# A change to a kernel

A Trainium2 kernel in raw Bass for eight cores. Each change is traced through the code before it is run; then its result is given, and at the end why.

## The inputs

From the reference program:

~~~python
kernel_name = 'mk_dlrm_tower_d1_rec_r8_9814b5'
~~~

The reference program's inputs, by name, type and shape, before any split over the cores:

~~~text
dense_ctx: float32 [2048, 16]
ids: int32 [2048, 40]
tbl_0: float32 [12500, 32]
tbl_1: float32 [1250, 32]
tbl_2: float32 [1000, 32]
tbl_3: float32 [12500, 32]
tbl_4: float32 [125000, 32]
tbl_5: float32 [125000, 32]
tbl_6: float32 [1000, 32]
tbl_7: float32 [125000, 32]
tbl_8: float32 [1250, 32]
tbl_9: float32 [1000, 32]
tbl_10: float32 [12500, 32]
tbl_11: float32 [1250, 32]
tbl_12: float32 [125000, 32]
tbl_13: float32 [12500, 32]
tbl_14: float32 [1250, 32]
tbl_15: float32 [1000, 32]
tbl_16: float32 [12500, 32]
tbl_17: float32 [12500, 32]
tbl_18: float32 [125000, 32]
tbl_19: float32 [12500, 32]
tbl_20: float32 [125000, 32]
tbl_21: float32 [1000, 32]
tbl_22: float32 [1000, 32]
tbl_23: float32 [1000, 32]
tbl_24: float32 [12500, 32]
tbl_25: float32 [12500, 32]
tbl_26: float32 [12500, 32]
tbl_27: float32 [1250, 32]
tbl_28: float32 [1000, 32]
tbl_29: float32 [1000, 32]
tbl_30: float32 [1000, 32]
tbl_31: float32 [12500, 32]
tbl_32: float32 [1000, 32]
tbl_33: float32 [1250, 32]
tbl_34: float32 [12500, 32]
tbl_35: float32 [1000, 32]
tbl_36: float32 [1000, 32]
tbl_37: float32 [1250, 32]
tbl_38: float32 [1000, 32]
tbl_39: float32 [12500, 32]
W_top1: float32 [796, 512]
b_top1: float32 [512]
W_top2: float32 [512, 256]
b_top2: float32 [256]
W_top3: float32 [256, 1]
L0_rec_W: float32 [780, 32, 32]
~~~

## The kernel

This version passes the check below.

~~~python
from contextlib import ExitStack
import numpy as np
import concourse.bass as bass
from concourse import mybir
from concourse.alu_op_type import AluOpType as ALU
F32 = mybir.dt.float32
I32 = mybir.dt.int32
ACT = mybir.ActivationFunctionType
CORES = 8
P = 128
FIELDS = 40
DIM = 32
PER = P // DIM
GROUPS = FIELDS // PER
BATCH = 2048
ROWS = BATCH // CORES
BT = ROWS // P
DENSE = 16
H1, H2 = 512, 256
M1, M2 = H1 // P, H2 // P
SMALL = (2, 6, 9, 15, 21, 22, 23, 28, 29, 30, 32, 35)
HOT = len(SMALL)
HOT_ROWS, LOW, LOW_BITS = 1000, 8, 3
HIGH = HOT_ROWS // LOW
HALVES = LOW * DIM // P
HOT_GROUPS = HOT // PER
KIND = "HHGHGGGGGG"
HOT_AT = [n for n in range(GROUPS) if KIND[n] == "H"]
COLD_AT = [n for n in range(GROUPS) if KIND[n] == "G"]
COLD = tuple(f for f in range(FIELDS) if f not in SMALL)
ORDER = [0] * FIELDS
for _i, _n in enumerate(HOT_AT):
    ORDER[PER * _n:PER * (_n + 1)] = SMALL[PER * _i:PER * (_i + 1)]
for _i, _n in enumerate(COLD_AT):
    ORDER[PER * _n:PER * (_n + 1)] = COLD[PER * _i:PER * (_i + 1)]
DIAGONAL = (((0, (1, 2)), (2, (3,)), (3, (0,))), ((1, (2, 3)),))
TILES = 4
def all_units():
    halves = [(n, h) for n in range(GROUPS) for h in range(n)]
    at = [[] for _ in range(GROUPS)]
    waiting = []
    for n in range(GROUPS):
        waiting += [(m, h) for m, h in halves if m == n]
        while len(waiting) > 1:
            two = sorted((waiting.pop(0), waiting.pop(0)), key=lambda x: x[1])
            at[n] += [("quad", two, 0), ("quad", two, 1)]
        if n % 2:
            at[n].append(("diagonal", n - 1))
    for half in waiting:
        at[GROUPS - 1].append(("half", half))
    return at
UNITS_AT = all_units()
UNIT_LIST = [u for us in UNITS_AT for u in us]
UNITS = len(UNIT_LIST)
TWO_BLOCKS = 2 * P // (TILES * PER)
LAST = UNITS // TWO_BLOCKS * TWO_BLOCKS
ZBLOCKS = 2 * (UNITS // TWO_BLOCKS) + 1
ZDENSE = (UNITS - LAST) * PER
SELS = P // (4 * PER)
assert UNITS - LAST == 2
def z_place(u, j):
    if u >= LAST:
        return ZBLOCKS - 1, DIM * j + PER * (u - LAST)
    r = u % TWO_BLOCKS
    return 2 * (u // TWO_BLOCKS) + j % 2, DIM * (2 * (r % 2) + j // 2) + PER * (r // 2)
FIRST_COL = []
_cols = 0
for _u in UNIT_LIST:
    if _u[0] == "quad":
        FIRST_COL.append(_cols if _u[2] == 0 else FIRST_COL[-1])
        _cols += 2 * P if _u[2] == 1 else 0
    else:
        FIRST_COL.append(_cols)
        _cols += TILES * P
W_COLS = _cols
PIECES = 5
def end_col(u):
    return FIRST_COL[u] + (2 if UNIT_LIST[u][0] == "quad" else TILES) * P
def tile_pairs(u):
    unit, out = UNIT_LIST[u], []
    for j in range(TILES):
        i, k = divmod(j, 2)
        if unit[0] == "quad":
            n, h = unit[1][k]
            q = 2 * unit[2] + i
            out.append((FIRST_COL[u] + P * k, [(q, PER * n + q, h, range(PER))]))
        elif unit[0] == "half":
            n, h = unit[1]
            out.append((FIRST_COL[u] + P * j, [(j, PER * n + j, h, range(PER))]))
        else:
            n = unit[1] + i
            out.append((FIRST_COL[u] + P * j, [(q, PER * n + q, n, places) for q, places in DIAGONAL[k]]))
    return out
def last_group(u):
    unit = UNIT_LIST[u]
    if unit[0] == "quad":
        return max(n for n, _ in unit[1])
    return unit[1][0] if unit[0] == "half" else unit[1] + 1
PIECE_ENDS = []
for _p in range(PIECES):
    _want = W_COLS * (_p + 1) // PIECES
    PIECE_ENDS.append(min((end_col(u) for u in range(UNITS) if end_col(u) >= _want), default=W_COLS))
PIECE_ENDS[-1] = W_COLS
PIECE_OF = [min(p for p in range(PIECES) if PIECE_ENDS[p] >= end_col(u)) for u in range(UNITS)]
T_RING = 3
PROD_RING = 6
WARM = 8
LATE = (2, 3)
def steps():
    order = [("warm",), ("one_hot", 0), ("one_hot", 1)]
    slots = []
    products = []
    waiting = []
    layer1 = []
    def slot(*what):
        slots.append(what)
        if what[0] in ("hot", "unit"):
            products.append(what)
        return len(slots) - 1
    def drain_two():
        u = waiting.pop(0)
        waiting.pop(0)
        order.append(("drain_units", u))
        if (u + 2) % TWO_BLOCKS == 0 or u + 2 == UNITS:
            blocks = sorted({z_place(u, j)[0] for j in range(TILES)})
            order.append(("zout", blocks))
            layer1.extend([("rest",)] + [("layer1", k, m) for k in blocks for m in range(M1) if m not in LATE])
    def piece_of_layer1():
        if layer1:
            order.append(layer1.pop(0))
    unit = 0
    for n in range(GROUPS):
        if KIND[n] == "H":
            g = HOT_AT.index(n)
            for half in range(HALVES):
                order.append(("fill_hot", slot("hot", g, half)))
            s = slot("turn", n)
            for half in range(HALVES):
                order.append(("drain_hot", s, g, half))
            order.append(("out", s, n))
            if g + 2 < HOT_GROUPS:
                order.append(("one_hot", g + 2))
        else:
            s = slot("turn", n)
            order += [("turn", s, n), ("out", s, n)]
        if n + 1 < GROUPS and KIND[n + 1] == "H" and n < 1:
            continue
        ready = [u for m in range(n + 1) for u in range(UNITS) if u >= unit and UNIT_LIST[u] in UNITS_AT[m]]
        while ready:
            if UNIT_LIST[ready[0]][0] == "quad":
                two = [ready.pop(0), ready.pop(0)]
                order.append(("fill_two", [slot("unit", u) for u in two], two))
            else:
                two = [ready.pop(0)]
                order.append(("fill_one", slot("unit", two[0]), two[0]))
            unit += len(two)
            while len(waiting) > 1:
                drain_two()
            piece_of_layer1()
            piece_of_layer1()
            waiting.extend(two)
    while len(waiting) > 1:
        drain_two()
    order += [x for x in layer1 if x != ("rest",)]
    late = slot("layer1")
    before_last = next(i for i, x in enumerate(order) if x == ("zout", [ZBLOCKS - 1])) - 1
    order[before_last:before_last] = [("late_layer1", late, k, m) for k in range(ZBLOCKS - 1) for m in LATE]
    order += [("late_layer1", late, ZBLOCKS - 1, m) for m in LATE]
    order.append(("layers23", slot("layer2"), slot("layer3")))
    return order, slots, products
ORDERED, SLOTS, PRODUCTS = steps()
PRODUCT_OF = {what: i for i, what in enumerate(PRODUCTS)}
PRODUCT_SLOT = [SLOTS.index(what) for what in PRODUCTS]
DRAINS = [x for x in ORDERED if x[0] in ("drain_hot", "drain_units")]
DRAIN_OF = {}
for _i, _x in enumerate(DRAINS):
    if _x[0] == "drain_hot":
        DRAIN_OF[PRODUCT_OF["hot", _x[2], _x[3]]] = _i
    else:
        DRAIN_OF[PRODUCT_OF["unit", _x[1]]] = DRAIN_OF[PRODUCT_OF["unit", _x[1] + 1]] = _i
DRAIN_OF_UNITS = {x[1]: i for i, x in enumerate(DRAINS) if x[0] == "drain_units"}
DRAIN_NUMBER = {x[1:]: i for i, x in enumerate(DRAINS)}
ZOUTS = [x[1] for x in ORDERED if x[0] == "zout"]
ZOUT_OF = {k: i for i, ks in enumerate(ZOUTS) for k in ks}
assert [x[2] for x in ORDERED if x[0] == "out"] == list(range(GROUPS))
assert [x for x in ORDERED if x[0] in ("drain_hot", "drain_units")] == DRAINS
def tower(nc, ids, hot_ids, consts, hot_tables, dense_t, place, tables, weights, w1, w2, out):
    with ExitStack() as ctx:
        def sb(name, shape, dt=F32):
            return ctx.enter_context(nc.sbuf_tensor(name, shape, dt))
        def ps(name, shape):
            return ctx.enter_context(nc.psum_tensor(name, shape, F32))
        def sem(name):
            return ctx.enter_context(nc.semaphore(name))
        idx = sb("idx", [P, BT, FIELDS], I32)
        hot_idx = sb("hot_idx", [P, HOT_GROUPS, PER * ROWS], I32)
        low = sb("low", [P, HOT_GROUPS, PER * ROWS], I32)
        high = sb("high", [P, 2, PER * ROWS], I32)
        one_hots = sb("one_hots", [P, 2, PER, ROWS])
        consts_sb = sb("consts_sb", [P, CONSTS])
        table = sb("table", [P, HOT, LOW * DIM])
        gathered = sb("gathered", [P, len(COLD_AT), BT, P])
        emb = sb("emb", [P, GROUPS, ROWS])
        w_sb = sb("w_sb", [P, W_COLS])
        prod = sb("prod", [P, PROD_RING, TILES, ROWS])
        z = sb("z", [P, ZBLOCKS, ROWS])
        dense = sb("dense", [DENSE, ROWS])
        place_sb = sb("place_sb", [DENSE, DIM])
        w1_sb = sb("w1_sb", [P, ZBLOCKS, H1])
        w2_sb = sb("w2_sb", [P, M1, H2])
        h1 = sb("h1", [P, M1, ROWS])
        h2 = sb("h2", [P, M2, ROWS])
        y = sb("y_sb", [1, ROWS])
        blank = sb("blank", [P, ROWS])
        blank2 = sb("blank2", [P, 1])
        ident = consts_sb[:, IDENT:IDENT + P]
        sel = consts_sb[:, SEL:SEL + SELS * DIM].rearrange("p (r m) -> p r m", r=SELS)
        fold = consts_sb[:, FOLD:FOLD + DIM]
        row_number = consts_sb[:, ROW:ROW + 1]
        low_number = consts_sb[:, LOWS:LOWS + HALVES]
        b1_sb = consts_sb[:, B1:B1 + M1]
        b2_sb = consts_sb[:, B2:B2 + M2]
        w3_sb = consts_sb[:, W3:W3 + M2]
        t_ps = ps("t_ps", [P, T_RING, TILES, ROWS])
        h1_ps = ps("h1_ps", [P, M1 - len(LATE), ROWS])
        z_ps = ps("z_ps", [P, 2, ROWS])
        idx_loaded = sem("idx_loaded")
        hot_loaded = [sem(f"hot_loaded{g}") for g in range(HOT_GROUPS)]
        consts_loaded = sem("consts_loaded")
        table_loaded = [sem(f"table_loaded{g}") for g in range(HOT_GROUPS)]
        dense_loaded = sem("dense_loaded")
        w_loaded = [sem(f"w_loaded{p}") for p in range(PIECES)]
        w1_loaded = sem("w1_loaded")
        w2_loaded = sem("w2_loaded")
        gather_done = [sem(f"gather_done{i}") for i in range(len(COLD_AT))]
        blank_ready = sem("blank_ready")
        low_ready = sem("low_ready")
        high_ready = sem("high_ready")
        hot_ready = sem("hot_ready")
        t_ready = sem("t_ready")
        p_ready = sem("p_ready")
        drained = sem("drained")
        turned = sem("turned")
        emb_ready = sem("emb_ready")
        z_out = sem("z_out")
        h1_ready = sem("h1_ready")
        a1_ready = sem("a1_ready")
        h2_ready = sem("h2_ready")
        a2_ready = sem("a2_ready")
        y_ready = sem("y_ready")
        y_copied = sem("y_copied")
        y_stored = sem("y_stored")
        block = ctx.enter_context(nc.Block())
        @block.sync
        def _(sp):
            def load_hot(g):
                own = slice(PER * g, PER * (g + 1))
                sp.dma_start(hot_idx[:, g, :], hot_ids[g:g + 1, :].broadcast_to([P, PER * ROWS])).then_inc(hot_loaded[g], 16)
                if g == 0:
                    sp.dma_start(consts_sb[:, :], consts).then_inc(consts_loaded, 16)
                sp.dma_start(table[:, own, :], hot_tables[:, own, :]).then_inc(table_loaded[g], 16)
            def load_weights(p):
                first = PIECE_ENDS[p - 1] if p else 0
                sp.dma_start(w_sb[:, first:PIECE_ENDS[p]], weights[:, first:PIECE_ENDS[p]]).then_inc(w_loaded[p], 16)
            sp.dma_start(idx[:, :, :], ids).then_inc(idx_loaded, 16)
            load_hot(0)
            load_hot(1)
            load_weights(0)
            load_hot(2)
            for p in range(1, PIECES):
                load_weights(p)
                if p == 2:
                    sp.dma_start(w1_sb[:, :, :], w1).then_inc(w1_loaded, 16)
            sp.dma_start(w2_sb[:, :, :], w2).then_inc(w2_loaded, 16)
            sp.dma_start(dense[:, :], dense_t).then_inc(dense_loaded, 16)
            sp.dma_start(place_sb[:, :], place).then_inc(dense_loaded, 16)
        @block.gpsimd
        def _(pool):
            pool.wait_ge(idx_loaded, 16)
            for i, n in enumerate(COLD_AT):
                for q in range(PER):
                    k = PER * n + q
                    for t in range(BT):
                        nc.gpsimd.indirect_dma_start(
                            gathered[:, i, t, DIM * q:DIM * (q + 1)], None, tables[ORDER[k]],
                            bass.IndirectOffsetOnAxis(ap=idx[:, t, k:k + 1], axis=0),
                        ).then_inc(gather_done[i], 16)
        @block.tensor
        def _(pe):
            def warm():
                pe.wait_ge(blank_ready, 1)
                for _ in range(WARM):
                    nc.tensor.matmul(z_ps[:, 0, :], blank[:, 0:P], blank[:, :], start=True, stop=True)
            def slot_free(s):
                if s < T_RING:
                    return
                what = SLOTS[s - T_RING]
                if what[0] == "turn":
                    pe.wait_ge(emb_ready, what[1] + 1)
                else:
                    pe.wait_ge(p_ready, PRODUCT_OF[what] + 1)
            def fill_hot(s):
                _, g, half = SLOTS[s]
                slot_free(s)
                if half == 0:
                    pe.wait_ge(table_loaded[g], 16)
                    pe.wait_ge(hot_ready, g + 1)
                for q in range(PER):
                    last = nc.tensor.matmul(t_ps[:, s % T_RING, q, :], table[0:HIGH, PER * g + q, P * half:P * (half + 1)],
                                            one_hots[0:HIGH, g % 2, q, :], start=True, stop=True)
                last.then_inc(t_ready, 1)
            def drain_hot(s, g, half):
                i = PRODUCT_OF["hot", g, half]
                if half == 0:
                    slot_free(s)
                    pe.wait_ge(consts_loaded, 16)
                pe.wait_ge(p_ready, i + 1)
                for q in range(PER):
                    last = nc.tensor.matmul(t_ps[DIM * q:DIM * (q + 1), s % T_RING, 0, :], fold,
                                            prod[:, i % PROD_RING, q, :], start=(half == 0), stop=(half == HALVES - 1))
                last.then_inc(drained, 1)
            def turn(s, n):
                i = COLD_AT.index(n)
                slot_free(s)
                pe.wait_ge(consts_loaded, 16)
                pe.wait_ge(gather_done[i], 16 * PER * BT)
                for t in range(BT):
                    last = nc.tensor.transpose(t_ps[:, s % T_RING, 0, P * t:P * (t + 1)], gathered[:, i, t, :], ident)
                last.then_inc(turned, 1)
            def tile(s, u, j):
                col, fields = tile_pairs(u)[j]
                q, f = fields[0][:2]
                rows = slice(DIM * q, DIM * (q + 1)) if UNIT_LIST[u][0] == "quad" else slice(0, P)
                return nc.tensor.matmul(t_ps[:, s % T_RING, j, :], w_sb[rows, col:col + P],
                                        emb[rows, f // PER, :], start=True, stop=True)
            def fill_one(s, u):
                pe.wait_ge(w_loaded[PIECE_OF[u]], 16)
                pe.wait_ge(emb_ready, last_group(u) + 1)
                slot_free(s)
                for j in range(TILES):
                    last = tile(s, u, j)
                last.then_inc(t_ready, 1)
            def fill_two(s, u):
                pe.wait_ge(w_loaded[PIECE_OF[u[1]]], 16)
                pe.wait_ge(emb_ready, last_group(u[1]) + 1)
                slot_free(s[0])
                slot_free(s[1])
                tile(s[0], u[0], 0)
                tile(s[0], u[0], 2)
                tile(s[1], u[1], 0)
                tile(s[1], u[1], 2)
                tile(s[0], u[0], 1)
                tile(s[0], u[0], 3).then_inc(t_ready, 1)
                tile(s[1], u[1], 1)
                tile(s[1], u[1], 3).then_inc(t_ready, 1)
            def drain_units(u):
                i = PRODUCT_OF["unit", u], PRODUCT_OF["unit", u + 1]
                pe.wait_ge(consts_loaded, 16)
                if u % TWO_BLOCKS == 0 and u:
                    pe.wait_ge(z_out, u // TWO_BLOCKS)
                pe.wait_ge(p_ready, i[1] + 1)
                if u < LAST:
                    r = u % TWO_BLOCKS // 2
                    for c in range(4):
                        last = nc.tensor.matmul(z_ps[DIM * c:DIM * (c + 1), :, :], sel[:, r, :],
                                                prod[:, i[c // 2] % PROD_RING, 2 * (c % 2):2 * (c % 2) + 2, :],
                                                start=(r == 0), stop=(r == SELS - 1))
                else:
                    for r in range(2):
                        for j in range(TILES):
                            last = nc.tensor.matmul(z_ps[DIM * j:DIM * (j + 1), 0, :], sel[:, r, :],
                                                    prod[:, i[r] % PROD_RING, j, :], start=(r == 0), stop=(r == 1))
                            if r == 0 and j == 0:
                                pe.wait_ge(dense_loaded, 32)
                                nc.tensor.matmul(z_ps[0:DIM, 0, :], place_sb[:, :], dense[:, :], start=False, stop=False)
                last.then_inc(drained, 1)
            def layer1(k, m):
                if m == 0:
                    pe.wait_ge(w1_loaded, 16)
                    pe.wait_ge(z_out, ZOUT_OF[k] + 1)
                last = nc.tensor.matmul(h1_ps[:, m, :], w1_sb[:, k, P * m:P * (m + 1)], z[:, k, :],
                                        start=(k == 0 and m == 0), stop=(k == ZBLOCKS - 1), skip_group_check=True)
                if k == ZBLOCKS - 1 and m == M1 - len(LATE) - 1:
                    last.then_inc(h1_ready, 1)
            def late_layer1(s, k, m):
                if (k, m) == (0, LATE[0]):
                    slot_free(s)
                last = nc.tensor.matmul(t_ps[:, s % T_RING, m - LATE[0], :], w1_sb[:, k, P * m:P * (m + 1)], z[:, k, :],
                                        start=(k == 0 and m == LATE[0]), stop=(k == ZBLOCKS - 1), skip_group_check=True)
                if (k, m) == (ZBLOCKS - 1, M1 - 1):
                    last.then_inc(h1_ready, 1)
            def layers23(s2, s3):
                pe.wait_ge(w2_loaded, 16)
                slot_free(s2)
                slot_free(s3)
                for k in range(M1):
                    pe.wait_ge(a1_ready, k + 1)
                    for m in range(M2):
                        last = nc.tensor.matmul(t_ps[:, s2 % T_RING, 2 * m, :], w2_sb[:, k, P * m:P * (m + 1)], h1[:, k, :],
                                                start=(k == 0), stop=(k == M1 - 1))
                        if k == M1 - 1:
                            last.then_inc(h2_ready, 1)
                for k in range(M2):
                    pe.wait_ge(a2_ready, k + 1)
                    last = nc.tensor.matmul(t_ps[0:1, s3 % T_RING, 0, :], w3_sb[:, k:k + 1], h2[:, k, :],
                                            start=(k == 0), stop=(k == M2 - 1))
                last.then_inc(y_ready, 1)
            for step, *a in ORDERED:
                if step == "warm":
                    warm()
                elif step == "fill_hot":
                    fill_hot(*a)
                elif step == "drain_hot":
                    drain_hot(*a)
                elif step == "turn":
                    turn(*a)
                elif step == "fill_one":
                    fill_one(*a)
                elif step == "fill_two":
                    fill_two(*a)
                elif step == "drain_units":
                    drain_units(*a)
                elif step == "layer1":
                    layer1(*a)
                elif step == "late_layer1":
                    late_layer1(*a)
                elif step == "layers23":
                    layers23(*a)
        @block.scalar
        def _(act):
            def emb_out(s, n):
                if KIND[n] == "H":
                    act.wait_ge(drained, DRAIN_NUMBER[s, HOT_AT.index(n), HALVES - 1] + 1)
                else:
                    act.wait_ge(turned, COLD_AT.index(n) + 1)
                nc.scalar.copy(emb[:, n, :], t_ps[:, s % T_RING, 0, :]).then_inc(emb_ready, 1)
            def zout(blocks):
                u = TWO_BLOCKS * (blocks[0] // 2 + 1) - 2 if len(blocks) == 2 else LAST
                act.wait_ge(drained, DRAIN_OF_UNITS[u] + 1)
                n = len(blocks)
                nc.scalar.copy(z[:, blocks[0]:blocks[0] + n, :], z_ps[:, 0:n, :]).then_inc(z_out, 1)
            def layers123(late, s2, s3):
                for m in range(M1):
                    act.wait_ge(h1_ready, m // 2 + 1)
                    source = t_ps[:, late % T_RING, m - LATE[0], :] if m in LATE else h1_ps[:, m, :]
                    nc.scalar.activation(h1[:, m, :], source, ACT.Relu, bias=b1_sb[:, m:m + 1]).then_inc(a1_ready, 1)
                for m in range(M2):
                    act.wait_ge(h2_ready, m + 1)
                    nc.scalar.activation(h2[:, m, :], t_ps[:, s2 % T_RING, 2 * m, :], ACT.Relu,
                                         bias=b2_sb[:, m:m + 1]).then_inc(a2_ready, 1)
                act.wait_ge(y_ready, 1)
                nc.scalar.copy(y[0:1, :], t_ps[0:1, s3 % T_RING, 0, :]).then_inc(y_copied, 1)
                act.wait_ge(y_copied, 1)
                act.dma_start(out, y[0:1, :]).then_inc(y_stored, 16)
            act.wait_ge(blank_ready, 1)
            nc.scalar.activation(blank2[:, :], blank[:, 0:1], ACT.Relu)
            act.wait_ge(consts_loaded, 16)
            for step, *a in ORDERED:
                if step == "out":
                    emb_out(*a)
                elif step == "zout":
                    zout(*a)
                elif step == "layers23":
                    layers123(SLOTS.index(("layer1",)), *a)
            act.wait_ge(y_stored, 16)
        @block.vector
        def _(dve):
            def one_hot(g):
                dve.wait_ge(hot_loaded[g], 16)
                nc.vector.tensor_scalar(high[:, g % 2, :], hot_idx[:, g, :], LOW_BITS, None,
                                        ALU.logical_shift_right).then_inc(high_ready, 1)
                nc.vector.tensor_scalar(low[:, g, :], hot_idx[:, g, :], LOW - 1, None, ALU.bitwise_and).then_inc(low_ready, 1)
                if g == 0:
                    dve.wait_ge(consts_loaded, 16)
                if g >= 2:
                    dve.wait_ge(t_ready, PRODUCT_OF["hot", g - 2, HALVES - 1] + 1)
                dve.wait_ge(high_ready, g + 1)
                nc.vector.tensor_scalar(one_hots[0:HIGH, g % 2, :, :].rearrange("p q b -> p (q b)"), high[0:HIGH, g % 2, :],
                                        row_number[0:HIGH], None, ALU.is_equal).then_inc(hot_ready, 1)
            def product(i):
                what, s = PRODUCTS[i], PRODUCT_SLOT[i]
                dve.wait_ge(t_ready, i + 1)
                if i >= PROD_RING:
                    dve.wait_ge(drained, DRAIN_OF[i - PROD_RING] + 1)
                if what[0] == "hot":
                    product_hot(i, s, *what[1:])
                else:
                    product_unit(i, s, what[1])
            def product_hot(i, s, g, half):
                dve.wait_ge(low_ready, g + 1)
                nc.vector.scalar_tensor_tensor(prod[:, i % PROD_RING, :, :].rearrange("p q b -> p (q b)"), low[:, g, :],
                                               low_number[:, half:half + 1],
                                               t_ps[:, s % T_RING, :, :].rearrange("p q b -> p (q b)"),
                                               ALU.is_equal, ALU.mult).then_inc(p_ready, 1)
            def product_unit(i, s, u):
                unit = UNIT_LIST[u]
                result, first = (x.rearrange("p (i k) b -> p i k b", i=2) for x in
                                 (prod[:, i % PROD_RING, :, :], t_ps[:, s % T_RING, :, :]))
                if unit[0] == "quad":
                    h, g = (x[1] for x in unit[1])
                    second = emb[:, h:g + 1:max(g - h, 1), :].unsqueeze(1)
                elif unit[0] == "half":
                    second = emb[:, unit[1][1]:unit[1][1] + 1, :].unsqueeze(1)
                else:
                    second = emb[:, unit[1]:unit[1] + 2, :].unsqueeze(2)
                dve.wait_ge(emb_ready, last_group(u) + 1)
                nc.vector.tensor_tensor(result, first, second.broadcast_to([P, 2, 2, ROWS]), ALU.mult).then_inc(p_ready, 1)
            nc.vector.memset(blank[:, :], 0.0).then_inc(blank_ready, 1)
            for step, *a in ORDERED:
                if step == "one_hot":
                    one_hot(*a)
                elif step == "fill_hot":
                    product(PRODUCT_OF[SLOTS[a[0]]])
                elif step == "fill_one":
                    product(PRODUCT_OF[SLOTS[a[0]]])
                elif step == "fill_two":
                    for s in a[0]:
                        product(PRODUCT_OF[SLOTS[s]])
IDENT = 0
SEL = IDENT + P
FOLD = SEL + SELS * DIM
ROW = FOLD + DIM
LOWS = ROW + 1
B1 = LOWS + HALVES
B2 = B1 + M1
W3 = B2 + M2
CONSTS = W3 + M2 + 3
def pair_number(i, j):
    return i * FIELDS - i * (i + 1) // 2 + (j - i - 1)
def pair_of(first, second):
    return pair_number(min(first, second), max(first, second)), first > second
def build(shapes):
    nc = bass.Bass("TRN2", target_bir_lowering=False)
    aps = {k: nc.dram_tensor(k, shape, mybir.dt.from_np(dtype), kind="ExternalInput").ap()
           for k, (shape, dtype) in shapes.items()}
    out = nc.dram_tensor("y", (1, ROWS), F32, kind="ExternalOutput").ap()
    tower(nc, aps["ids"], aps["hot_ids"], aps["consts"], aps["hot_tables"], aps["dense_t"], aps["place"],
          {f: aps[f"tbl_{f}"] for f in COLD}, aps["weights"], aps["w1"], aps["w2"], out)
    return nc
def kernel(**inputs):
    from concourse.bass_utils import run_bass_kernel_spmd
    a = {k: np.asarray(v) for k, v in inputs.items()}
    pairs = a["L0_rec_W"]
    turned = pairs.transpose(0, 2, 1)
    weights = np.zeros((PER, DIM, W_COLS // DIM, DIM), np.float32)
    w1 = np.zeros((P, ZBLOCKS, H1), np.float32)
    for u in range(UNITS):
        for j, (col, fields) in enumerate(tile_pairs(u)):
            block, row = z_place(u, j)
            for q, field, h, places in fields:
                for p in places:
                    k, is_turned = pair_of(ORDER[field], ORDER[PER * h + p])
                    weights[q, :, col // DIM + p, :] = turned[k] if is_turned else pairs[k]
                    w1[row + p, block] = a["W_top1"][k]
    w1[ZDENSE:ZDENSE + DENSE, ZBLOCKS - 1] = a["W_top1"][-DENSE:]
    place = np.zeros((DENSE, DIM), np.float32)
    place[np.arange(DENSE), ZDENSE + np.arange(DENSE)] = 1.0
    consts = np.zeros((P, CONSTS), np.float32)
    consts[np.arange(P), IDENT + np.arange(P)] = 1.0
    for r in range(SELS):
        for p in range(PER):
            consts[DIM * p:DIM * (p + 1), SEL + DIM * r + PER * r + p] = 1.0
    consts[np.arange(P), FOLD + np.arange(P) % DIM] = 1.0
    consts[:, ROW] = np.arange(P)
    for half in range(HALVES):
        consts[:, LOWS + half] = P // DIM * half + np.arange(P) // DIM
    consts[:, B1:B1 + M1] = a["b_top1"].reshape(M1, P).T
    consts[:, B2:B2 + M2] = a["b_top2"].reshape(M2, P).T
    consts[:, W3:W3 + M2] = a["W_top3"].reshape(M2, P).T
    hot_tables = np.zeros((P, HOT, LOW * DIM), np.float32)
    for i, f in enumerate(SMALL):
        hot_tables[:HIGH, i, :] = a[f"tbl_{f}"].reshape(HIGH, LOW * DIM)
    shared = {
        "weights": weights.reshape(P, W_COLS),
        "w1": w1,
        "place": place,
        "consts": consts,
        "hot_tables": hot_tables,
        "w2": np.ascontiguousarray(a["W_top2"].reshape(M1, P, H2).transpose(1, 0, 2)),
    }
    for f in COLD:
        shared[f"tbl_{f}"] = np.ascontiguousarray(a[f"tbl_{f}"])
    ids = a["ids"][:, list(ORDER)].reshape(CORES, BT, P, FIELDS).transpose(0, 2, 1, 3)
    hot_ids = a["ids"][:, list(SMALL)].reshape(CORES, ROWS, HOT_GROUPS, PER).transpose(0, 2, 3, 1)
    hot_ids = hot_ids.reshape(CORES, HOT_GROUPS, PER * ROWS)
    dense_t = a["dense_ctx"].reshape(CORES, ROWS, DENSE).transpose(0, 2, 1)
    maps = [{**shared, "ids": np.ascontiguousarray(ids[c]), "hot_ids": np.ascontiguousarray(hot_ids[c]),
             "dense_t": np.ascontiguousarray(dense_t[c])}
            for c in range(CORES)]
    nc = build({k: (v.shape, v.dtype) for k, v in maps[0].items()})
    r = run_bass_kernel_spmd(nc, maps, core_ids=list(range(CORES)))
    return np.concatenate([r.results[c]["y"].reshape(ROWS, 1) for c in range(CORES)])
~~~

## The check

Each version is built for the chip and then run in the instruction-level simulator with its race detector on. The run must end, and the outputs must be finite and agree with the reference within bounds. A version can fail by a data race, a semaphore race, a deadlock, NaN or inf, wrong values, a read of memory that it has not written, or a refusal by the build. The simulator fills memory that was never written with NaN and refuses most reads of bytes that still belong to an earlier tile.

## Change 1, to the kernel above

~~~diff
--- before.py
+++ after.py
@@ -18,15 +18,20 @@
 DENSE = 16
 H1, H2 = 512, 256
 M1, M2 = H1 // P, H2 // P
-SMALL = (2, 6, 9, 15, 21, 22, 23, 28, 29, 30, 32, 35)
-HOT = len(SMALL)
-HOT_ROWS, LOW, LOW_BITS = 1000, 8, 3
-HIGH = HOT_ROWS // LOW
-HALVES = LOW * DIM // P
-HOT_GROUPS = HOT // PER
 KIND = "HHGHGGGGGG"
 HOT_AT = [n for n in range(GROUPS) if KIND[n] == "H"]
 COLD_AT = [n for n in range(GROUPS) if KIND[n] == "G"]
+HOT_GROUPS = len(HOT_AT)
+SMALL = (2, 6, 9, 15, 21, 22, 23, 28, 29, 30, 32, 35, 36, 38, 1, 8, 11, 14, 27, 33)[:PER * HOT_GROUPS]
+SMALL_ROWS = (1000,) * 14 + (1250,) * 6
+HOT = len(SMALL)
+GROUP_ROWS = [max(SMALL_ROWS[PER * g:PER * (g + 1)]) for g in range(HOT_GROUPS)]
+LOW_BITS = [3 if rows <= 8 * P else 4 for rows in GROUP_ROWS]
+LOW = [1 << bits for bits in LOW_BITS]
+HIGH = [-(-rows // low) for rows, low in zip(GROUP_ROWS, LOW)]
+PARTS = [low * DIM // P for low in LOW]
+TABLE_COLS = [PER * low * DIM for low in LOW]
+TABLE_AT = [sum(TABLE_COLS[:g]) for g in range(HOT_GROUPS + 1)]
 COLD = tuple(f for f in range(FIELDS) if f not in SMALL)
 ORDER = [0] * FIELDS
 for _i, _n in enumerate(HOT_AT):
@@ -132,11 +137,12 @@
     for n in range(GROUPS):
         if KIND[n] == "H":
             g = HOT_AT.index(n)
-            for half in range(HALVES):
-                order.append(("fill_hot", slot("hot", g, half)))
+            order += [("fill_hot", slot("hot", g, 0)), ("fill_hot", slot("hot", g, 1))]
             s = slot("turn", n)
-            for half in range(HALVES):
-                order.append(("drain_hot", s, g, half))
+            for part in range(PARTS[g]):
+                order.append(("drain_hot", s, g, part))
+                if part + 2 < PARTS[g]:
+                    order.append(("fill_hot", slot("hot", g, part + 2)))
             order.append(("out", s, n))
             if g + 2 < HOT_GROUPS:
                 order.append(("one_hot", g + 2))
@@ -193,12 +199,12 @@
         def sem(name):
             return ctx.enter_context(nc.semaphore(name))
         idx = sb("idx", [P, BT, FIELDS], I32)
-        hot_idx = sb("hot_idx", [P, HOT_GROUPS, PER * ROWS], I32)
-        low = sb("low", [P, HOT_GROUPS, PER * ROWS], I32)
-        high = sb("high", [P, 2, PER * ROWS], I32)
+        hot_idx = sb("hot_idx", [P, 2, PER * ROWS], I32)
+        low = sb("low", [P, 2, PER * ROWS], I32)
+        high = sb("high", [P, PER * ROWS], I32)
         one_hots = sb("one_hots", [P, 2, PER, ROWS])
         consts_sb = sb("consts_sb", [P, CONSTS])
-        table = sb("table", [P, HOT, LOW * DIM])
+        table = sb("table", [P, TABLE_AT[-1]])
         gathered = sb("gathered", [P, len(COLD_AT), BT, P])
         emb = sb("emb", [P, GROUPS, ROWS])
         w_sb = sb("w_sb", [P, W_COLS])
@@ -217,7 +223,7 @@
         sel = consts_sb[:, SEL:SEL + SELS * DIM].rearrange("p (r m) -> p r m", r=SELS)
         fold = consts_sb[:, FOLD:FOLD + DIM]
         row_number = consts_sb[:, ROW:ROW + 1]
-        low_number = consts_sb[:, LOWS:LOWS + HALVES]
+        low_number = consts_sb[:, LOWS:LOWS + max(PARTS)]
         b1_sb = consts_sb[:, B1:B1 + M1]
         b2_sb = consts_sb[:, B2:B2 + M2]
         w3_sb = consts_sb[:, W3:W3 + M2]
@@ -254,11 +260,14 @@
         @block.sync
         def _(sp):
             def load_hot(g):
-                own = slice(PER * g, PER * (g + 1))
-                sp.dma_start(hot_idx[:, g, :], hot_ids[g:g + 1, :].broadcast_to([P, PER * ROWS])).then_inc(hot_loaded[g], 16)
+                own = slice(TABLE_AT[g], TABLE_AT[g + 1])
+                if g >= 2:
+                    sp.wait_ge(low_ready, g - 1)
+                    sp.wait_ge(high_ready, g - 1)
+                sp.dma_start(hot_idx[:, g % 2, :], hot_ids[g:g + 1, :].broadcast_to([P, PER * ROWS])).then_inc(hot_loaded[g], 16)
                 if g == 0:
                     sp.dma_start(consts_sb[:, :], consts).then_inc(consts_loaded, 16)
-                sp.dma_start(table[:, own, :], hot_tables[:, own, :]).then_inc(table_loaded[g], 16)
+                sp.dma_start(table[0:HIGH[g], own], hot_tables[0:HIGH[g], own]).then_inc(table_loaded[g], 16)
             def load_weights(p):
                 first = PIECE_ENDS[p - 1] if p else 0
                 sp.dma_start(w_sb[:, first:PIECE_ENDS[p]], weights[:, first:PIECE_ENDS[p]]).then_inc(w_loaded[p], 16)
@@ -266,8 +275,9 @@
             load_hot(0)
             load_hot(1)
             load_weights(0)
-            load_hot(2)
             for p in range(1, PIECES):
+                if p + 1 < HOT_GROUPS:
+                    load_hot(p + 1)
                 load_weights(p)
                 if p == 2:
                     sp.dma_start(w1_sb[:, :, :], w1).then_inc(w1_loaded, 16)
@@ -300,24 +310,25 @@
                 else:
                     pe.wait_ge(p_ready, PRODUCT_OF[what] + 1)
             def fill_hot(s):
-                _, g, half = SLOTS[s]
+                _, g, part = SLOTS[s]
                 slot_free(s)
-                if half == 0:
+                if part == 0:
                     pe.wait_ge(table_loaded[g], 16)
                     pe.wait_ge(hot_ready, g + 1)
                 for q in range(PER):
-                    last = nc.tensor.matmul(t_ps[:, s % T_RING, q, :], table[0:HIGH, PER * g + q, P * half:P * (half + 1)],
-                                            one_hots[0:HIGH, g % 2, q, :], start=True, stop=True)
+                    col = TABLE_AT[g] + LOW[g] * DIM * q + P * part
+                    last = nc.tensor.matmul(t_ps[:, s % T_RING, q, :], table[0:HIGH[g], col:col + P],
+                                            one_hots[0:HIGH[g], g % 2, q, :], start=True, stop=True)
                 last.then_inc(t_ready, 1)
-            def drain_hot(s, g, half):
-                i = PRODUCT_OF["hot", g, half]
-                if half == 0:
+            def drain_hot(s, g, part):
+                i = PRODUCT_OF["hot", g, part]
+                if part == 0:
                     slot_free(s)
                     pe.wait_ge(consts_loaded, 16)
                 pe.wait_ge(p_ready, i + 1)
                 for q in range(PER):
                     last = nc.tensor.matmul(t_ps[DIM * q:DIM * (q + 1), s % T_RING, 0, :], fold,
-                                            prod[:, i % PROD_RING, q, :], start=(half == 0), stop=(half == HALVES - 1))
+                                            prod[:, i % PROD_RING, q, :], start=(part == 0), stop=(part == PARTS[g] - 1))
                 last.then_inc(drained, 1)
             def turn(s, n):
                 i = COLD_AT.index(n)
@@ -430,7 +441,7 @@
         def _(act):
             def emb_out(s, n):
                 if KIND[n] == "H":
-                    act.wait_ge(drained, DRAIN_NUMBER[s, HOT_AT.index(n), HALVES - 1] + 1)
+                    act.wait_ge(drained, DRAIN_NUMBER[s, HOT_AT.index(n), PARTS[HOT_AT.index(n)] - 1] + 1)
                 else:
                     act.wait_ge(turned, COLD_AT.index(n) + 1)
                 nc.scalar.copy(emb[:, n, :], t_ps[:, s % T_RING, 0, :]).then_inc(emb_ready, 1)
@@ -467,16 +478,17 @@
         def _(dve):
             def one_hot(g):
                 dve.wait_ge(hot_loaded[g], 16)
-                nc.vector.tensor_scalar(high[:, g % 2, :], hot_idx[:, g, :], LOW_BITS, None,
+                nc.vector.tensor_scalar(high[:, :], hot_idx[:, g % 2, :], LOW_BITS[g], None,
                                         ALU.logical_shift_right).then_inc(high_ready, 1)
-                nc.vector.tensor_scalar(low[:, g, :], hot_idx[:, g, :], LOW - 1, None, ALU.bitwise_and).then_inc(low_ready, 1)
+                nc.vector.tensor_scalar(low[:, g % 2, :], hot_idx[:, g % 2, :], LOW[g] - 1, None,
+                                        ALU.bitwise_and).then_inc(low_ready, 1)
                 if g == 0:
                     dve.wait_ge(consts_loaded, 16)
                 if g >= 2:
-                    dve.wait_ge(t_ready, PRODUCT_OF["hot", g - 2, HALVES - 1] + 1)
+                    dve.wait_ge(t_ready, PRODUCT_OF["hot", g - 2, PARTS[g - 2] - 1] + 1)
                 dve.wait_ge(high_ready, g + 1)
-                nc.vector.tensor_scalar(one_hots[0:HIGH, g % 2, :, :].rearrange("p q b -> p (q b)"), high[0:HIGH, g % 2, :],
-                                        row_number[0:HIGH], None, ALU.is_equal).then_inc(hot_ready, 1)
+                nc.vector.tensor_scalar(one_hots[0:HIGH[g], g % 2, :, :].rearrange("p q b -> p (q b)"),
+                                        high[0:HIGH[g], :], row_number[0:HIGH[g]], None, ALU.is_equal).then_inc(hot_ready, 1)
             def product(i):
                 what, s = PRODUCTS[i], PRODUCT_SLOT[i]
                 dve.wait_ge(t_ready, i + 1)
@@ -486,10 +498,10 @@
                     product_hot(i, s, *what[1:])
                 else:
                     product_unit(i, s, what[1])
-            def product_hot(i, s, g, half):
+            def product_hot(i, s, g, part):
                 dve.wait_ge(low_ready, g + 1)
-                nc.vector.scalar_tensor_tensor(prod[:, i % PROD_RING, :, :].rearrange("p q b -> p (q b)"), low[:, g, :],
-                                               low_number[:, half:half + 1],
+                nc.vector.scalar_tensor_tensor(prod[:, i % PROD_RING, :, :].rearrange("p q b -> p (q b)"), low[:, g % 2, :],
+                                               low_number[:, part:part + 1],
                                                t_ps[:, s % T_RING, :, :].rearrange("p q b -> p (q b)"),
                                                ALU.is_equal, ALU.mult).then_inc(p_ready, 1)
             def product_unit(i, s, u):
@@ -521,7 +533,7 @@
 FOLD = SEL + SELS * DIM
 ROW = FOLD + DIM
 LOWS = ROW + 1
-B1 = LOWS + HALVES
+B1 = LOWS + max(PARTS)
 B2 = B1 + M1
 W3 = B2 + M2
 CONSTS = W3 + M2 + 3
@@ -562,14 +574,18 @@
             consts[DIM * p:DIM * (p + 1), SEL + DIM * r + PER * r + p] = 1.0
     consts[np.arange(P), FOLD + np.arange(P) % DIM] = 1.0
     consts[:, ROW] = np.arange(P)
-    for half in range(HALVES):
-        consts[:, LOWS + half] = P // DIM * half + np.arange(P) // DIM
+    for part in range(max(PARTS)):
+        consts[:, LOWS + part] = P // DIM * part + np.arange(P) // DIM
     consts[:, B1:B1 + M1] = a["b_top1"].reshape(M1, P).T
     consts[:, B2:B2 + M2] = a["b_top2"].reshape(M2, P).T
     consts[:, W3:W3 + M2] = a["W_top3"].reshape(M2, P).T
-    hot_tables = np.zeros((P, HOT, LOW * DIM), np.float32)
+    hot_tables = np.zeros((P, TABLE_AT[-1]), np.float32)
     for i, f in enumerate(SMALL):
-        hot_tables[:HIGH, i, :] = a[f"tbl_{f}"].reshape(HIGH, LOW * DIM)
+        g, q = divmod(i, PER)
+        rows = np.zeros((HIGH[g] * LOW[g], DIM), np.float32)
+        rows[:SMALL_ROWS[i]] = a[f"tbl_{f}"]
+        col = TABLE_AT[g] + LOW[g] * DIM * q
+        hot_tables[:HIGH[g], col:col + LOW[g] * DIM] = rows.reshape(HIGH[g], LOW[g] * DIM)
     shared = {
         "weights": weights.reshape(P, W_COLS),
         "w1": w1,
~~~

### Trace

1. Hunks in order.
- Constants: `LOW`, `HIGH`, `PARTS`, `TABLE_AT` become per-group lists; `KIND` is unchanged.
- `steps()`: the hot fill/drain order is rewritten over `PARTS[g]`.
- Buffers: `hot_idx` and `low` go from 3 slots to 2, `high` from 2 to 1, `table` becomes flat.
- `low_number` takes its width from `max(PARTS)`.
- `load_hot`: two waits, the slot `g % 2`, and a table DMA of `HIGH[g]` partitions; `load_hot(2)` moves into the loop.
- PE: `fill_hot` and `drain_hot` index the flat table and use `PARTS[g]`.
- ACT: the drain number uses `PARTS`.
- DVE: `one_hot` and `product_hot` use the reduced buffers.
- Host: constant offsets and table packing.

2. Constants by hand. `KIND = "HHGHGGGGGG"` gives `HOT_AT = [0, 1, 3]`, so `HOT_GROUPS = 3` and `SMALL` is cut to its first 12 entries, the same fields as before. `SMALL_ROWS[0:12]` is all 1000, so `GROUP_ROWS = [1000]*3`. Since 1000 <= 1024, `LOW_BITS = [3]*3`, `LOW = [8]*3`, `HIGH = [125]*3`, `PARTS = [2]*3`. `TABLE_COLS` is 4*8*32 = 1024 each and `TABLE_AT = [0, 1024, 2048, 3072]`. The 16-low-row path is not used, and no 1250-row table is in a hot group. `HALVES` has no remaining reader: each old use is replaced in the diff.

3. Schedule. For a hot group the slots are hot 0, hot 1, turn. Then come drain 0, drain 1, and `if part + 2 < PARTS[g]` is 2 < 2, false. This is the old order, so product numbers, bank-ring slots and drain numbers do not move. The last drain key is `(s, g, 1)`, which ACT looks up as `PARTS[...] - 1 = 1`. The PSUM accumulation flags are `start` at part 0 and `stop` at part 1, as before.

4. Table layout. The host writes field i at `col = TABLE_AT[g] + 256*q` over 256 columns and rows 0..124. PE reads `table[0:125, col:col+128]` with `col = TABLE_AT[g] + 256*q + 128*part`. First: g=0, q=0, part=0 is 0..127. Last: g=2, q=3, part=1 starts at 2048+768+128 = 2944 and ends at 3072, exactly the width. Column c of a row holds low row c//32, dimension c%32. `low_number` for part 1 is 4 + p//32, which matches. Partitions 125..127 are now never loaded; is any of them read? The matmul stops at `HIGH[g]` = 125, and no other line reads `table`. Closed.

5. The table DMA moves 125 partitions. By the Trainium skill's DMA page the engine count on HWDGE is the largest divisor of 125 not above 16, so 5. The sequencer adds the remaining 11, and only the full 16 means that the data has landed. `pe.wait_ge(table_loaded[g], 16)` waits for the full count, on a semaphore private to g. At 25 rows of 4096 bytes per engine, the descriptor count is tiny. Speed changes, correctness does not.

6. Can `load_hot(2)` overwrite `hot_idx[:, 0, :]` under its readers? The readers are the shift and the mask of `one_hot(0)`, with `.then_inc(high_ready, 1)` and `.then_inc(low_ready, 1)`. SP waits for `low_ready >= 1` and `high_ready >= 1`, both attached to the completing instructions. Only DVE increments either semaphore, and the first increment of each belongs to g=0. `one_hot(1)` reads slot 1 and can only raise the counts to 2. The DMA is issued after both reads. `one_hot(2)` then waits for `hot_loaded[2] >= 16`. No other increment can meet these waits.

7. Does this wait close a cycle? SP has already issued ids, hot 0, consts, table 0, hot 1, table 1 and weights 0. `one_hot(0)` needs only `hot_loaded[0]` for the two instructions in question; the memset ahead of it waits for nothing. So `low_ready` reaches 1 without any later SP work. In the loop `p + 1 < 3` holds only at p=1, so group 2 is loaded exactly once, before weights 1. DVE may stop at `hot_loaded[2]` in `one_hot(2)`, but SP's wait is already met by then. No cycle.

8. `high` is one buffer now. DVE issues, for g=0: shift writes `high`, mask writes `low[:, 0]`, `dve.wait_ge(high_ready, 1)`, is_equal reads `high[0:125]`. For g=1: `dve.wait_ge(hot_loaded[1], 16)`, shift writes all of `high`. Write-after-read: is the g=1 shift held behind the g=0 is_equal? No wait on `hot_ready` stands between them on DVE. The two are on one queue, which the skill's PSUM page calls strict FIFO, and the VectorE page says the next op starts only when the pipe empties, except that an op which is not held starts earlier. Its warning and its measurements concern a later read missing an earlier write; here an earlier read streams ahead of a later write. A later instruction on one in-order datapath puts its first output after the earlier one has fetched its inputs. The residual risk is a race detector that demands a semaphore for this direction too; the skill does not say.

9. The other directions on `high`. Read-after-write in g=1: `dve.wait_ge(high_ready, 2)` precedes the is_equal, and 2 is reached only by the second shift. Write-after-write: before the g=1 shift DVE has waited for `high_ready >= 1`, so the first write is complete. For g=2 the earlier write was waited for as well, at count 2.

10. `low[:, 0, :]` is rewritten by `one_hot(2)`. DVE order is one_hot 0, one_hot 1, products hot(0,0) and hot(0,1), one_hot 2. Both readers of slot 0 come first on the same queue, so this is the kind of step 8. Between hot(0,1) and the mask stands the shift of g=2, an intervening DVE instruction. The old write was confirmed by `dve.wait_ge(low_ready, 1)` in `product_hot`. Products of group 1 read slot 1, which one_hot 2 leaves alone. Group 2's products wait for `low_ready >= 3`, the third mask.

11. `one_hots[:, 0]` for g=2 is guarded by `t_ready >= PRODUCT_OF["hot", 0, 1] + 1`, which is 2. PE fills hot(0,0) and hot(0,1) without needing `one_hot(2)`, so the wait can be met, and matmuls complete in order.

12. Legality and space. The shift immediate 3 and mask immediate 7 are the old values on int32 SBUF. The new operands stay within SBUF and start at partition 0. `hot_idx`, `low` and `high` each shrink by 4096 bytes per partition and `table` is unchanged, so space falls. `LOWS` and `B1` offsets stay equal, since `max(PARTS)` is 2.

13. Weighing. With the unchanged `KIND` the arithmetic equals the old kernel's, and the new cross-engine reuse of `hot_idx` is closed by the two SP waits. The riskiest new access is the g=1 shift into `high` right behind the g=0 is_equal; it is closed by in-order issue on DVE, with `dve.wait_ge(high_ready, g + 1)` covering the write-read direction. The forecast is a pass, the remaining doubt being a reported race on that write-after-read.

Verdict before the run: it passes the check (chance of passing: 85 in 100).

### Result

The version failed with a data race.

~~~text
RaceCondition: Single-core race (core 0)
WRITE(high) without proper synchronization with prior op READ(high) which is DVE instruction #4, but this WRITE is only synchronized with DVE instructions through #2.
Prior Instruction I-880 : DVE TensorScalarPtr out=[dt.float32@one_hots_set:[[2048, 125], [1, 1024]]] in=[dt.int32@high_set:[[1024, 125], [1, 1024]], dt.float32@consts_sb_set+416:[[430, 125], [1, 1]]] op0=AluOpType.is_equal reverse0=False op1=AluOpType.bypass reverse1=False apply_transpose=False is_tensor_scalar_addr=False is_scalar_tensor_tensor=False is_tensor_tensor_scan=False negate_second_output=False  update:S[hot_ready]++1
Current Instruction I-882 : DVE TensorScalarPtr out=[dt.int32@high_set:[[1024, 128], [1, 1024]]] in=[dt.int32@hot_idx_set+1024:[[2048, 128], [1, 1024]], 3] op0=AluOpType.logical_shift_right reverse0=False op1=AluOpType.bypass reverse1=False apply_transpose=False is_tensor_scalar_addr=False is_scalar_tensor_tensor=False is_tensor_tensor_scan=False negate_second_output=False  update:S[high_ready]++1
~~~

## Trying a fix

Step 8 names the pair: I-882, the g=1 shift, writes `high` while synchronized only through DVE #2; I-880, the g=0 is_equal and DVE #4, reads it. A repair must wait for `hot_ready` before the shift and, for step 10's like reuse of `low`, `p_ready` before the mask.

~~~diff
--- before.py
+++ after.py
@@ -479,6 +479,10 @@
             def one_hot(g):
                 dve.wait_ge(hot_loaded[g], 16)
+                if g:
+                    dve.wait_ge(hot_ready, g)
                 nc.vector.tensor_scalar(high[:, :], hot_idx[:, g % 2, :], LOW_BITS[g], None,
                                         ALU.logical_shift_right).then_inc(high_ready, 1)
+                if g >= 2:
+                    dve.wait_ge(p_ready, PRODUCT_OF["hot", g - 2, PARTS[g - 2] - 1] + 1)
                 nc.vector.tensor_scalar(low[:, g % 2, :], hot_idx[:, g % 2, :], LOW[g] - 1, None,
                                         ALU.bitwise_and).then_inc(low_ready, 1)
~~~

`hot_ready` at g means that the is_equal of g-1 has completed, so the shift may overwrite `high`. At g=2, `p_ready` at 2 covers both products that read `low[:, 0, :]`. The awaited instructions are already issued on DVE and need nothing later from it, so no cycle arises. The main remaining risk is an unseen fault in the waits on SP for `low_ready` and `high_ready`; their counts look ordered, which favours a pass. Chance of passing: 91 in 100.

The patched version passed the check.

The run confirms that the check passes with both waits in place; it does not show that each is needed, since neither was tested alone, and the patched version was not run on a chip. The patch cures the fault and keeps the smaller buffers. These waits are not the only possible repair, as the "must" above suggests: with its two old slots, `high` would need no `hot_ready` wait on DVE. It gives up any overlap on DVE between an `is_equal` and the next group's shift, and between a group's last product and the mask that reuses its `low` slot.

## Why change 1 failed

The deciding rule comes from the check's message: queue order on DVE is not synchronization, even for a read followed by a write.

Before the change, `high[:, g % 2, :]` gave g=1 another slot. For g=2, the `t_ready` wait in `product` already implied that PE had seen `hot_ready` >= 1, so the g=0 read was over. `low[:, g, :]` was never reused.

Chip harm is unclear from the rules that step 8 cites.

The trace in hindsight. Step 8 went wrong. It had the exact pair and noted that "No wait on `hot_ready` stands between them on DVE", then closed it with "A later instruction on one in-order datapath puts its first output after the earlier one has fetched its inputs". The ordering rules that it cites do not prove this, and the detector was left as a residual doubt. The printed code showed what was missing: `high_ready` >= 1 covers only the shift, and the `is_equal`'s own increment, `hot_ready`, was awaited by PE alone.

Step 10 repeated the error for `low`. The intervening shift is no completion wait, and `t_ready` >= 2 does not cover the products, so the mask of g=2 was likely a second race (not run separately). The patched version waits for `p_ready` >= 2 there. Step 9 checked the other directions on `high` but not the g=2 shift against the g=1 read, likely a third (not run separately).

Step 13 therefore credited in-order issue with a protection that the check does not grant. Steps 6, 7 and 11 hold: the cross-engine reuse is ordered and its waits can be met.

To carry over. When a change cuts the slots of a buffer, find for each new overwrite of what a compute instruction reads a wait or an explicit drain that proves the last reader has completed, directly or through another engine, even when reader and writer share the DVE queue. A wait for the producer's increment that precedes the read, here `high_ready` >= 1, does not cover the reader.
